# A change to a kernel

A Trainium2 kernel in raw Bass. Each change is traced through the code before it is run; then its result is given, and at the end why.

## The inputs

From the reference program:

~~~python
kernel_name = 'mk_macaron_d2_jaxref_r4_fb6e44'
~~~

The reference program's inputs, by name, type and shape:

~~~text
L0_attn_x: float32 [4, 1024, 256]
L0_attn_W_attn: float32 [768, 256]
L0_attn_W_proj: float32 [256, 256]
L0_ffn_kernel: float32 [256, 256]
L0_ffn_bias: float32 [256]
L0_ffn_a: float32 [256, 16]
L0_ffn_b: float32 [16, 256]
L1_attn_W_qkv: float32 [768, 256]
L1_attn_W_out: float32 [256, 256]
L1_attn_b_out: float32 [256]
L1_ffn_r1_w: float32 [128, 262]
L1_ffn_r1_b: float32 [128]
L1_ffn_r2_w: float32 [32, 128]
L1_ffn_w_up: float32 [32, 1024, 256]
L1_ffn_w_down: float32 [32, 256, 512]
L1_ffn_a_up: float32 [16, 256, 256]
L1_ffn_a_down: float32 [16, 256, 128]
~~~

## The kernel

This version passes the check below. Parts that the changes do not touch are left out, as marked.

~~~python
import collections
import itertools
from contextlib import ExitStack
import concourse.bass as bass
from concourse import mybir
ALU = mybir.AluOpType
ACT = mybir.ActivationFunctionType
F32 = mybir.dt.float32
BF16 = mybir.dt.bfloat16
I32 = mybir.dt.int32
AX_X = mybir.AxisListType.X
RMAX = bass.bass_isa.ReduceOp.max
P = 128
BATCH, SEQ, C = 4, 1024, 256
TOKENS = BATCH * SEQ
TILES = TOKENS // P
# ... lines 17 to 23 left out
class Stage:
    def __init__(self, nc, name):
        self.nc, self.name, self.ctx, self.sems = nc, name, ExitStack(), []
    def sb(self, name, shape, dt=F32):
        return self.ctx.enter_context(self.nc.sbuf_tensor(f"{self.name}_{name}", shape, dt))
    def sem(self, name):
        self.sems.append(self.nc.alloc_semaphore(name=f"{self.name}_{name}"))
        return self.sems[-1]
# ... lines 32 to 35 left out
class Chain:
    def __init__(self, eng, sem):
        self.eng, self.sem, self.base, self.n = eng, sem, 0, 0
    def link(self, ins):
        ins.then_inc(self.sem, 1)
        self.n += 1
        self.eng.wait_ge(self.sem, self.base + self.n)
    def enter(self, turn, per):
        self.outer, self.per = self.base + self.n, per
        self.base, self.n = turn * per + self.outer, 0
    def leave(self, turns):
        assert self.n == self.per, (self.n, self.per)
        self.base, self.n = self.outer + turns * self.per, 0
# ... lines 49 to 59 left out
    chain.link(nc.vector.scalar_tensor_tensor(out=tmp, in0=tmp, scalar=0.25, in1=tmp, op0=ALU.mult, op1=ALU.mult))
# ... lines 61 to 76 left out
def first_ffn(nc, s, o, w_dram, b_dram, a_dram, lora_b_dram, x_dram):
    st = Stage(nc, "ffn1")
    sb, sem = st.sb, st.sem
# ... lines 80 to 97 left out
    full, taken = banks.full, banks.taken
# ... lines 99 to 108 left out
    with nc.Block(no_gpsimd_drain=True) as block:
        @block.sync
        def _(sp):
# ... lines 112 to 116 left out
            for g in range(1, GROUPS):
                sp.dma_start(s.x[:, GT * g:GT * g + GT, :], x_view[g]).then_inc(x_in[g], 16)
                if g == 1:
                    sp.dma_start(bias_raw[:], b_dram.rearrange("(o c) -> o c", o=1).broadcast_to([P, C])).then_inc(bias_in, 16)
        @block.gpsimd
        def _(pool):
# ... lines 123 to 126 left out
            nc.gpsimd.affine_select(out=s.ident[:], in_=s.ident[:], compare_op=ALU.not_equal, fill=1.0,
                                    base=0, pattern=[[-1, P]], channel_multiplier=1).then_inc(ident_made, 1)
            chain.link(nc.gpsimd.memset(mask_f[:], 0.0))
            for level in range(7):
                n, size, at = 64 >> level, 4 << level, P - (P >> level)
                for half in range(2):
                    v = mask_f[:, half * P + at:half * P + at + n]
                    chain.link(nc.gpsimd.affine_select(out=v, in_=v, compare_op=ALU.is_ge, fill=MASKED,
                                                       base=half * P - size + 1, pattern=[[-size, n]],
                                                       channel_multiplier=1))
            for half in range(2):
                v = mask_f[:, half * P + P - 1:half * P + P]
                nc.gpsimd.affine_select(out=v, in_=v, compare_op=ALU.is_ge, fill=MASKED, base=half * P - 2 * P + 1,
                                        pattern=[[0, 1]], channel_multiplier=1).then_inc(mask_made, 1)
# ... lines 141 to 146 left out
            chain.link(nc.gpsimd.affine_select(out=o.tail_count[:, BT - 1:BT], in_=o.tail_count[:, BT - 1:BT],
                                               compare_op=ALU.is_ge, fill=2.0, base=P - 2, pattern=[[0, 1]],
                                               channel_multiplier=-1))
            chain.link(nc.gpsimd.affine_select(out=o.head_sum[:], in_=o.head_sum[:], compare_op=ALU.is_ge, fill=0.0,
                                               base=0, pattern=[[-HD, HEADS // CC]], channel_multiplier=1))
            chain.link(nc.gpsimd.affine_select(out=o.head_sum[:], in_=o.head_sum[:], compare_op=ALU.is_ge, fill=0.0,
                                               base=HD - 1, pattern=[[HD, HEADS // CC]], channel_multiplier=-1))
# ... lines 154 to 166 left out
            def bias(g):
# ... lines 168 to 170 left out
                nc.gpsimd.tensor_tensor(xg, xg, s.ffn_bias[:].rearrange("p (o c) -> p o c", o=1)
                                        .broadcast_to([P, GT, C]), ALU.add).then_inc(biased, 1)
# ... lines 173 to 184 left out
        def _(v):
# ... lines 186 to 214 left out
            nc.vector.tensor_copy(top_row[:], top[:].broadcast_to([1, P])).then_inc(top_made, 1)
# ... lines 216 to 258 left out
        def _(pe):
# ... lines 260 to 297 left out
        def _(act):
# ... lines 299 to 333 left out
HEADS, HD = 16, 16
QUAD = 4
# ... lines 336 to 347 left out
        self.bank, self.n, self.per = bank, n, per
# ... lines 349 to 352 left out
class Banks:
    def __init__(self, st):
        self.full = [st.sem(f"bank{b}_full") for b in range(8)]
        self.taken = [st.sem(f"bank{b}_taken") for b in range(8)]
        self.per = [0] * 8
    def start(self, eng):
        for count in self.full + self.taken:
            eng.sem_inc(count, 1)
# ... lines 361 to 371 left out
    sb = o.st.sb
# ... lines 373 to 387 left out
    at = (b * SC + j) * n
    return o.v_aug[:, at:at + n].rearrange("p (h d) -> p h d", d=HD + 1)
def load_quad(sp, o, n, k_hat, q_hat, landed):
    b, q = n // QUADS, n % QUADS
    rows = slice(q * QUAD * HD, (q + 1) * QUAD * HD)
    for i, part in enumerate(K_PARTS):
        sp.dma_start(k_hat[i * HD:(i + 1) * HD], o.k_parts[b, part, rows].rearrange("(h d) t -> d h t", d=HD)).then_inc(landed, 16)
    for i, part in enumerate(Q_PARTS):
        sp.dma_start(q_hat[i * HD:(i + 1) * HD], o.q_parts[b, part, rows].rearrange("(h d) t -> d h t", d=HD)).then_inc(landed, 16)
def attention_front(nc, s, o, wqkv_dram):
    st = Stage(nc, "attnf")
    sb, sem = st.sb, st.sem
# ... lines 400 to 413 left out
    full, taken = banks.full, banks.taken
# ... lines 415 to 438 left out
        sem(n) for n in ("w_in", "dve", "pool_chain", "normed", "tails_made", "sets_made"))
# ... lines 440 to 443 left out
    with nc.Block(no_gpsimd_drain=True) as block:
        @block.sync
        def _(sp):
            banks.start(sp)
            sp.dma_start(w[:], wqkv_dram.rearrange("(k p) f -> p k f", p=P)).then_inc(w_in, 16)
            for b in range(BATCH):
# ... lines 450 to 457 left out
                last = u_vt[b, BT // 2 - 1]
# ... lines 459 to 470 left out
        def _(pool):
# ... lines 472 to 487 left out
        def _(v):
# ... lines 489 to 520 left out
            def split(b, x, uses, parts, out_sem, done):
# ... lines 522 to 526 left out
                nc.vector.tensor_copy(parts[:, 0], x).then_inc(done, 1)
                v.wait_ge(done, NPART * b + 1)
                chain.link(nc.vector.tensor_tensor(r, x, parts[:, 0], ALU.subtract))
                nc.vector.tensor_copy(parts[:, 1], r).then_inc(done, 1)
                v.wait_ge(done, NPART * b + 2)
                nc.vector.tensor_tensor(parts[:, 2], r, parts[:, 1], ALU.subtract).then_inc(done, 1)
                v.wait_ge(done, NPART * b + 3)
# ... lines 534 to 563 left out
        def _(pe):
# ... lines 565 to 620 left out
        def _(act):
# ... lines 622 to 659 left out
def attention_main(nc, s, o, wproj_dram, router_drams):
    st = Stage(nc, "attnm")
    sb, sem = st.sb, st.sem
# ... lines 663 to 675 left out
    on = tail_v
# ... lines 677 to 680 left out
    A_TILES = [(0, 1), (2, 3), (4,), (5,), (6,), (7,)]
# ... lines 682 to 684 left out
        at = {}
# ... lines 686 to 693 left out
        at = backs()
# ... lines 695 to 714 left out
    full, taken = banks.full, banks.taken
# ... lines 716 to 739 left out
        sem(n) for n in ("dve", "probs_used", "m_split", "tl_ready", "tail_exp", "weighted", "tailv_made", "on_made", "ones_made"))
# ... lines 741 to 744 left out
    with nc.Block(no_gpsimd_drain=True) as block:
        @block.sync
        def _(sp):
# ... lines 748 to 774 left out
        def _(pool):
# ... lines 776 to 793 left out
        def _(v):
            chain = Chain(v, dve)
            def highest(n, h, t):
                u, tiles = u_a[n, h, t], A_TILES[t]
# ... lines 798 to 823 left out
            def weigh(b):
                z = b % 2
                v.wait_ge(tail_exp, b + 1)
                nc.vector.tensor_tensor(tail_p[:, z], tail_p[:, z], o.tail_count[:].rearrange("p (t o) -> p t o", o=1)
                                        .broadcast_to([P, BT, HEADS]), ALU.mult).then_inc(weighted, 1)
# ... lines 829 to 870 left out
        def _(pe):
# ... lines 872 to 972 left out
        def _(act):
# ... lines 974 to 1024 left out
EXPERTS, INTER, GROUPS_A, A_INTER = 32, 512, 16, 128
CAP = int(1.25 * TOKENS / EXPERTS)
SLOTS = EXPERTS * CAP
SCALE_A = 0.05
HIDDEN = C // 2
STATS = 5
PAIRS = (INTER + A_INTER) // P
EQ = 4
# ... lines 1033 to 1039 stand in the diff
PARTS = P // HALF
PT = TILES // PARTS
COLS = PT * P
HIGH = [4 ** k for k in range(6, -1, -1)]
LOW = [4 ** k for k in range(7, -1, -1)]
ROUNDS = len(HIGH) + len(LOW)
FETCH = [(0, 4), (1, 2), (3,)]
TAIL = EQ
SIDE, HOTS = 4, 8
class RouterSetup:
    def __init__(self, st, s, drams):
        self.s, self.drams = s, drams
        self.loaded, self.pool_chain = st.sem("loaded"), st.sem("router_chain")
        self.mean_w = st.sb("mean_w", [P, HIDDEN])
        self.ints = st.sb("ints", [P, P], I32)
        self.mine = st.sb("mine", [P, P], F32)
    def load(self, sp):
        s, loaded, mean_w = self.s, self.loaded, self.mean_w
        r1_dram, r1s_dram, mean_dram, r1b_dram, r2_dram = self.drams
        sp.dma_start(s.r1[:], r1_dram.rearrange("(k p) h -> p k h", p=P)).then_inc(loaded, 16)
        sp.dma_start(s.r1s[:], r1s_dram).then_inc(loaded, 16)
        sp.dma_start(mean_w[:], mean_dram.rearrange("(o h) -> o h", o=1).broadcast_to([P, HIDDEN])).then_inc(loaded, 16)
        sp.dma_start(s.r1b[:], r1b_dram.rearrange("(h o) -> h o", o=1)).then_inc(loaded, 16)
        sp.dma_start(s.r2[:], r2_dram).then_inc(loaded, 16)
    def constants(self, nc, pool):
        s, ints, pool_chain = self.s, self.ints, self.pool_chain
        chain = Chain(pool, pool_chain)
        at = 0
        for out, pattern, base, step in ((s.e_down, [[-1, EXPERTS]], EXPERTS, 0),
                                         (s.tile_no, [[1, 2 * TILES]], 0, 0), (s.row_no, [[0, 1]], 1, 1)):
            n = pattern[0][1]
# ... lines 1071 to 1078 stand in the diff
        chain.link(nc.gpsimd.tensor_copy(s.same_e[:].rearrange("p (j e) -> p j e", e=HALF), self.mine[:, 0:HALF].rearrange(
            "p (o e) -> p o e", o=1).broadcast_to([P, PARTS, HALF])))
        chain.link(nc.gpsimd.tensor_copy(s.fold[:], s.ident[:, 0:VALUES * HALF]))
        for j in range(1, P // (VALUES * HALF)):
            chain.link(nc.gpsimd.tensor_tensor(s.fold[:], s.fold[:], s.ident[:, VALUES * HALF * j:VALUES * HALF * (j + 1)], ALU.add))
        chain.link(nc.gpsimd.iota(ints[:, 0:P], [[1, P]], base=1, channel_multiplier=0))
        chain.link(nc.gpsimd.tensor_copy(self.mine[:], ints[:, 0:P]))
# ... lines 1086 to 1091 left out
        chain.link(nc.gpsimd.iota(ints[:, at:at + 4], [[1, 4]], base=0, channel_multiplier=0))
        chain.link(nc.gpsimd.tensor_copy(s.tries_no[:], ints[:, at:at + 4]))
        chain.link(nc.gpsimd.memset(s.may_under[:, 0:1], float(CAP - TOKENS) / PARTS))
        chain.link(nc.gpsimd.memset(s.may_under[:, 1:2], float(2 * CAP - TOKENS - TOKENS // 2) / PARTS))
        chain.link(nc.gpsimd.memset(s.may_under[:, 2:3], float(2 * CAP - TOKENS) / PARTS))
        chain.link(nc.gpsimd.memset(s.limit[:, 0:1], float(TOKENS - CAP)))
        chain.link(nc.gpsimd.memset(s.limit[:, 1:3], float(TOKENS - 2 * CAP)))
    def fold_mean(self, nc, v):
        s, loaded, mean_w = self.s, self.loaded, self.mean_w
        v.wait_ge(loaded, 80)
# ... lines 1102 to 1104 left out
def alloc_moe(nc, s):
    sb = nc.alloc_sbuf_tensor
    s.r1 = sb("r1", [P, CC, HIDDEN], F32)
    s.r1s = sb("r1s", [STATS, HIDDEN], F32)
    s.r1b = sb("r1b", [HIDDEN, 1], F32)
    s.r2 = sb("r2", [HIDDEN, EXPERTS], F32)
# ... lines 1111 to 1117 stand in the diff
    s.twice_b = sb("twice_b", [P, P], BF16)
    s.half = sb("half", [P, TILES], F32)
    s.tiny = sb("tiny", [P, 1], F32)
    s.tries_no = sb("tries_no", [P, 4], F32)
    s.may_under = sb("may_under", [P, 3], F32)
    s.limit = sb("limit", [P, 3], F32)
    s.fold = sb("fold", [P, VALUES * HALF], F32)
    s.xn_rows = nc.dram_tensor("xn_rows", (TOKENS, ROW), F32, kind="Internal").ap()
    s.x_sum = nc.dram_tensor("x_sum", (TOKENS + SPARE, C), F32, kind="Internal").ap()
class Moe:
    def __init__(self, nc, s, name, up_dram, down_dram, aup_dram, adown_dram, out=None):
# ... lines 1129 to 1138 left out
        self.of_pick = st.sb("of_pick", [P, QUADS_E, ST_TILES, 2])
        self.gather_i = st.sb("gather_i", [P, SLOT_TILES], I32)
        self.scatter_i = st.sb("scatter_i", [P, QUADS_E * 2 * ST_TILES], I32)
        self.up_in, self.down_in = ([st.sem(f"{n}_in{k}") for k in range(EQ)] for n in ("up", "down"))
        self.a_up_in, self.a_down_in = ([st.sem(f"a_{n}_in{k}") for k in range(EQ // 2)] for n in ("up", "down"))
        self.x_kept = st.sem("x_kept")
        self.total = s.x_sum if out is None else out
    def make_choices(self, nc, s):
# ... lines 1147 to 1151 left out
        self.choices = [Choice(nc, s, self, 0)]
        self.choices.append(Choice(nc, s, self, 1, self.choices[0]))
        self.xg = st.sb("xg", [P, 2, ST_TILES, ROW])
        self.x_in = [[st.sem(f"x_in{q}_{i}") for i in range(len(FETCH))] for q in range(2)]
        self.rows = s.xn_rows
    def gather(self, pool, quad):
        q = quad % 2
        for i, tiles in enumerate(FETCH):
            for k in tiles:
                at = quad * ST_TILES + k
                pool.indirect_dma_start(self.xg[:, q, k, :], None, self.rows,
                                        bass.IndirectOffsetOnAxis(ap=self.gather_i[:, at:at + 1], axis=0),
                                        bounds_check=TOKENS - 1, oob_is_err=True).then_inc(self.x_in[q][i], 16)
    def load_up(self, sp, e, k):
        sp.dma_start(self.w_up[k][:], self.drams[0][bass.ds(e, 1)].rearrange("o p c j -> (o p) c j")).then_inc(self.up_in[k], 16)
    def load_down(self, sp, e, k):
        sp.dma_start(self.w_down[k][:], self.drams[1][bass.ds(e, 1)].rearrange("o p c j -> (o p) c j")).then_inc(self.down_in[k], 16)
    def load_a_up(self, sp, g, k):
        sp.dma_start(self.a_up[k][:], self.drams[2][bass.ds(g, 1)].rearrange("o p c j -> (o p) c j")).then_inc(self.a_up_in[k], 16)
    def load_a_down(self, sp, g, k):
        sp.dma_start(self.a_down[k][:], self.drams[3][bass.ds(g, 1)].rearrange("o p j -> (o p) j")).then_inc(self.a_down_in[k], 16)
class Choice:
    def __init__(self, nc, s, m, half, earlier=None):
        self.nc, self.s, self.m, self.half = nc, s, m, half
        st, name = m.st, f"c{half}_"
        def sb(n, shape, dt=F32):
            return st.sb(name + n, shape, dt)
        self.score, self.above = sb("score", [P, COLS]), sb("above", [P, COLS])
        if earlier is None:
# ... lines 1181 to 1187 left out
        self.steps, self.level, self.quota, self.one = (sb(n, [P, 1]) for n in ("steps", "level", "quota", "one"))
        self.count, self.base = sb("count", [P, 2]), sb("base", [P, 2])
        self.pos = sb("pos", [P, 2, TILES], BF16)
        self.by_place = sb("by_place", [P, CAP])
        self.quads = QUADS_E // 2
        self.tiles = SLOT_TILES // 2
# ... lines 1194 to 1200 stand in the diff
            st.sem(name + n) for n in (
                "scored", "score_turned", "score_copied", "halved", "high_made", "low_made", "tried", "parted", "counted", "signed",
                "totaled", "tied", "offset", "placed", "place_turned", "pos_made", "valued", "hot_made", "slotted", "copied", "listed",
                "rows_known", "slots_made", "dve"))
        self.bank, self.score_bank = 4, 6 + half
    def of_half(self, rows):
        return rows[:, :, HALF * self.half:HALF * (self.half + 1)]
    def bind(self, v):
        self.chain = Chain(v, self.dve)
    def scores(self, v, missed, prob, groups=range(PT)):
        for g in groups:
            tiles = slice(g, TILES, PT)
            self.nc.vector.scalar_tensor_tensor(
                out=self.above[:, g * P:(g + 1) * P].rearrange("p (j e) -> p j e", e=HALF), in0=self.of_half(missed)[:, tiles],
                scalar=4.0, in1=self.of_half(prob)[:, tiles], op0=ALU.mult, op1=ALU.add).then_inc(self.scored, 1)
    def halves(self, v):
        nc = self.nc
        v.wait_ge(self.score_copied, 1)
        bits = self.score[:].bitcast(I32)
        nc.vector.memset(self.one[:], 1.0)
        nc.vector.tensor_scalar(self.n_above[:].bitcast(I32), bits, 16, None, ALU.arith_shift_right).then_inc(self.halved, 1)
        nc.vector.tensor_scalar(self.n_equal[:].bitcast(I32), bits, 0xFFFF, None, ALU.bitwise_and).then_inc(self.halved, 1)
# ... lines 1223 to 1246 left out
    def decide(self, v, k, split):
# ... lines 1248 to 1254 left out
        nc.vector.scalar_tensor_tensor(out=self.tries[:], in0=self.steps[:].broadcast_to([P, 4]), scalar=float((HIGH + LOW)[k]),
                                       in1=self.ahead[:], op0=ALU.mult, op1=ALU.add).then_inc(self.tried, 1)
    def ties(self, v):
# ... lines 1258 to 1260 left out
        nc.vector.tensor_scalar(self.above[:], self.score[:], self.level[:], None, ALU.is_gt, ALU.add, accum_out=self.count[:, 0:1])
        nc.vector.tensor_scalar(self.equal[:], self.score[:], self.level[:], None, ALU.is_equal, ALU.add,
                                accum_out=self.count[:, 1:2]).then_inc(self.tied, 1)
    def scan(self, v, i):
        nc, s = self.nc, self.s
        if i == 0:
            v.wait_ge(self.offset, 1)
            nc.vector.tensor_scalar(self.quota[:], s.ps[:, self.bank, 4:5], -1.0, float(CAP), ALU.mult, ALU.add)
            self.chain.link(nc.vector.tensor_copy(self.base[:], s.ps[:, self.bank, 6:8]))
        ones = self.one[:].broadcast_to([P, COLS])
        out, of = ((self.n_above, self.above), (self.n_equal, self.equal))[i]
        self.chain.link(nc.vector.tensor_tensor_scan(out[:], ones, of[:], self.base[:, i:i + 1], ALU.mult, ALU.add))
# ... lines 1273 to 1292 left out
    def hots(self, v, n):
# ... lines 1294 to 1297 left out
        self.nc.vector.tensor_tensor(
            self.m.hot[:, i, t // SIDE:(t + HOTS) // SIDE], self.m.place_no[:].rearrange("p (o n) q -> p o n q", o=1).broadcast_to(shape),
            self.pos[:, i, t:t + HOTS].rearrange("p (b o q) -> p b o q", o=1, q=SIDE).broadcast_to(shape),
            ALU.is_equal).then_inc(self.hot_made, 1)
    def lists(self, v):
        nc, s, m, chain = self.nc, self.s, self.m, self.chain
        of_pick = m.of_pick[:, self.quads * self.half:self.quads * (self.half + 1)]
        gather_i = m.gather_i[:, self.tiles * self.half:self.tiles * (self.half + 1)]
        scatter_i = m.scatter_i[:, 2 * self.tiles * self.half:2 * self.tiles * (self.half + 1)]
        held, token, added, spare = self.held, self.token, self.added, self.spare
        v.wait_ge(self.listed, 1)
        by_quad = held[:].rearrange("p n (q k) -> p n q k", k=ST_TILES)
# ... lines 1310 to 1316 left out
        of_quad = token[:].rearrange("p (q k) -> p q k", k=ST_TILES)
        first, second = of_pick[:, :, :, 0], of_pick[:, :, :, 1]
        chain.link(nc.vector.scalar_tensor_tensor(out=token[:], in0=held[:, 0], scalar=float(P), in1=held[:, 1],
                                                  op0=ALU.mult, op1=ALU.add))
        chain.link(nc.vector.tensor_scalar(second, of_quad, float(TOKENS), None, ALU.is_gt))
        chain.link(nc.vector.scalar_tensor_tensor(out=of_quad, in0=second, scalar=-float(TOKENS), in1=of_quad,
                                                  op0=ALU.mult, op1=ALU.add))
        nc.vector.tensor_scalar(gather_i, token[:], -1.0, 0.0, ALU.add, ALU.max).then_inc(self.rows_known, 1)
# ... lines 1325 to 1339 stand in the diff
    def lows(self, pool):
        pool.wait_ge(self.halved, 2)
        self.nc.gpsimd.tensor_scalar(self.equal[:], self.n_equal[:].bitcast(I32), 0.5, None, ALU.add).then_inc(self.low_made, 1)
    def values(self, pool):
        nc, s, m = self.nc, self.s, self.m
        for i in range(2):
            mine, out = self.of_half(m.pick[i]), m.value[:, i, self.half]
            nc.gpsimd.tensor_tensor(out[:, :, 0:HALF], mine, s.tile_no[:, i * TILES:(i + 1) * TILES].rearrange(
                "p (t o) -> p t o", o=1).broadcast_to([P, TILES, HALF]), ALU.mult)
# ... lines 1349 to 1353 left out
    def highs(self, act):
        act.wait_ge(self.halved, 2)
        self.nc.scalar.activation(self.score[:], self.n_above[:].bitcast(I32), ACT.Copy, bias=0.5).then_inc(self.high_made, 1)
# ... lines 1357 to 1374 left out
    def total(self, pe, k, split):
# ... lines 1376 to 1394 left out
    def offsets(self, pe):
        nc, s = self.nc, self.s
        pe.wait_ge(self.tied, 1)
        nc.tensor.matmul(s.ps[:, self.bank, 4:5], s.same_e[:], self.count[:, 0:1], start=True, stop=True)
        nc.tensor.matmul(s.ps[:, self.bank, 6:8], s.before_e[:], self.count[:], start=True, stop=True).then_inc(self.offset, 1)
# ... lines 1400 to 1405 left out
    def table(self, pe, k):
        pe.wait_ge(self.pos_made, 2)
        pe.wait_ge(self.hot_made, k + 1)
        last = 2 * TILES - 1
        for n in range(k * HOTS, (k + 1) * HOTS):
            i, t = divmod(n, TILES)
            rows = slice(t % 4 * VALUES * HALF, (t % 4 + 1) * VALUES * HALF)
# ... lines 1413 to 1423 left out
class RouterFront:
    RING = 3
    def __init__(self, nc, st, s, m):
        self.nc, self.s, self.m = nc, s, m
        sb, sem = st.sb, st.sem
# ... lines 1429 to 1444 left out
        self.full, self.taken = banks.full, banks.taken
    def store(self, sp, g):
        sp.wait_ge(self.var_made, g + 1)
        sp.dma_start(self.total_view[g], self.s.x[:, GT * g:GT * g + GT, :]).then_inc(self.m.x_kept, 16)
        sp.wait_ge(self.normed, g + 1)
        sp.dma_start(self.rows_view[g], self.xn[:, g % self.RING]).then_inc(self.rows_out[g % self.RING], 16)
    def stored(self, sp):
# ... lines 1452 to 1485 left out
    def extremes(self, v, g):
# ... lines 1487 to 1489 left out
        rows = self.xn[:, g % self.RING]
# ... lines 1491 to 1507 left out
    def count(self, act, g, ks):
        act.wait_ge(self.near_made, g + 1)
        if g >= 3:
            act.wait_ge(self.full[self.u_s[g - 3].bank], self.u_s[g - 3].after(0))
        for k in ks:
            ins = self.nc.scalar.activation(self.size[:, g % 2, k, :], self.near[:, g % 2, k, :], ACT.Sign,
                                            accum_out=self.stat[:, g % 3, k, 4:5])
            if k == GT - 1:
                ins.then_inc(self.counted, 1)
# ... lines 1517 to 1559 left out
        for before in (self.u_x[g, 0], self.u_x[g, 1], self.u_s[g]):
# ... lines 1561 to 1577 left out
        elif what in ("turn_s", "hidden", "logits"):
            {"turn_s": self.u_s, "hidden": self.u_h, "logits": self.u_l}[what][g] = use()
class Picks:
    STEPS = 11
    def __init__(self, nc, s, m, chain, tiles):
        self.nc, self.s, self.m, self.chain, self.tiles = nc, s, m, chain, tiles
        self.key = m.key[:, tiles]
    def step(self, n, made=None):
        nc, m, tiles, key = self.nc, self.m, self.tiles, self.key
        prob, pick1, pick2 = (of[:, tiles] for of in (m.prob, *m.pick))
        many = tiles.stop - tiles.start
# ... lines 1589 to 1591 left out
        down = self.s.e_down[:].rearrange("p (o e) -> p o e", o=1).broadcast_to([P, many, EXPERTS])
# ... lines 1593 to 1618 left out
PICKED = slice(0, TILES - 2 * GT)
def ffn_router(nc, s, name, m):
# ... lines 1621 to 1625 left out
    sem = st.sem
# ... lines 1627 to 1629 left out
    full, taken = banks.full, banks.taken
# ... lines 1631 to 1644 left out
    with nc.Block(no_gpsimd_drain=True) as block:
        @block.sync
        def _(sp):
# ... lines 1648 to 1652 left out
        def _(pool):
            def bias(g):
                pool.wait_ge(normed, g + 1)
                xg = s.x[:, GT * g:GT * g + GT, :]
                nc.gpsimd.tensor_tensor(xg, xg, s.ffn_bias[:].rearrange("p (o c) -> p o c", o=1)
                                        .broadcast_to([P, GT, C]), ALU.add).then_inc(biased, 1)
# ... lines 1659 to 1671 left out
        def _(v):
# ... lines 1673 to 1700 left out
            for tiles, last in ((slice(0, 4 * GT), 3), (slice(4 * GT, PICKED.stop), GROUPS - 3)):
                picks = Picks(nc, s, m, chain, tiles)
                v.wait_ge(taken[r.u_l[last].bank], r.u_l[last].after(0))
# ... lines 1704 to 1706 left out
        def _(pe):
# ... lines 1708 to 1736 left out
        def _(act):
# ... lines 1738 to 1771 left out
def route(nc, s, st, m, room):
    sb, sem = st.sb, st.sem
    prob, (pick1, pick2) = m.prob, m.pick
    first, second = m.choices
    key, col, done, rest = m.key, m.col, PICKED, slice(PICKED.stop, TILES)
    share, ints = room[:, 0:TILES * (ROW - C)], room[:, TILES * (ROW - C):TILES * (ROW - C) + CAP].bitcast(I32)
# ... lines 1778 to 1780 left out
        sem(n) for n in ("dve", "exped", "zeroed", "shared", "shares_out", "cleared", "counted"))
    share_view = s.xn_rows[:, C:ROW].rearrange("(t p) i -> p t i", p=P)
    def sync(sp):
        for k in range(EQ):
            m.load_up(sp, k, k)
            if k == EQ - 1:
                sp.wait_ge(second.scored, PT)
# ... lines 1788 to 1796 left out
    def gpsimd(pool):
        nc.gpsimd.iota(ints[:], [[1, CAP]], base=1, channel_multiplier=0).then_inc(counted, 1)
# ... lines 1799 to 1809 left out
    def scalar(act):
        nc.scalar.activation(prob[:, done], key[:, done], ACT.Exp).then_inc(exped, 1)
# ... lines 1812 to 1833 left out
    def vector(v):
        chain = Chain(v, dve)
        first.bind(v)
        def per_expert(c):
            return c.rearrange("p (t o) -> p t o", o=1).broadcast_to([P, TILES, EXPERTS])
        total, exp2, m1, m2 = (col[:, i, :] for i in (1, 3, 5, 6))
        def missed(choice):
            nc.vector.scalar_tensor_tensor(out=choice.of_half(key), in0=choice.of_half(pick1), scalar=-1.0,
                                           in1=choice.of_half(pick2), op0=ALU.add, op1=ALU.add)
        def shares(choice):
            chain.link(nc.vector.tensor_tensor(choice.of_half(prob), choice.of_half(prob), total.rearrange(
                "p (t o) -> p t o", o=1).broadcast_to([P, TILES, HALF]), ALU.mult))
# ... lines 1846 to 1850 left out
        nc.vector.tensor_reduce(total[:, done], prob[:, done], AX_X, ALU.add)
        v.wait_ge(exped, 2)
        v.wait_ge(m.picked, 1)
        chain.link(nc.vector.tensor_reduce(total[:, rest], prob[:, rest], AX_X, ALU.add))
        chain.link(nc.vector.reciprocal(total, total))
# ... lines 1856 to 1858 left out
        def beside(k):
            if k == 3:
                missed(second)
            elif k == 4:
                shares(second)
            elif 5 <= k < 5 + PT:
                second.scores(v, key, prob, [k - 5])
            elif k == 9:
                v.wait_ge(exped, 3)
                nc.vector.tensor_scalar(m1, total, unit[:], None, ALU.mult)
                chain.link(nc.vector.tensor_tensor(m2, total, exp2, ALU.mult))
            elif k == 10:
                chain.link(nc.vector.tensor_tensor(total, m1, m2, ALU.add))
            elif k == 11:
                chain.link(nc.vector.reciprocal(total, total))
            elif k == 12:
                chain.link(nc.vector.tensor_scalar(total, total, 0.5, None, ALU.mult))
            elif k == 13:
                v.wait_ge(cleared, 1)
                nc.vector.tensor_tensor(share[:, :, 0], m1, total, ALU.mult)
                nc.vector.tensor_tensor(share[:, :, 1], m2, total, ALU.mult).then_inc(shared, 1)
# ... lines 1880 to 1897 left out
def experts(nc, s, st, m, y):
    sb, sem = st.sb, st.sem
    w_up, w_down, a_up, a_down = m.w_up, m.w_down, m.a_up, m.a_down
    up_in, down_in, a_up_in, a_down_in = m.up_in, m.down_in, m.a_up_in, m.a_down_in
    of_pick, scatter_i, total, x_kept, xg, x_in = m.of_pick, m.scatter_i, m.total, m.x_kept, m.xg, m.x_in
    QE = EQ * CAP
    TURNS = EXPERTS // (2 * EQ)
    picked = sb("picked", [P, 2, ST_TILES, 2])
    weight = sb("weight", [P, 2, ST_TILES])
    xgT = sb("xgT", [P, 2, CC, QE])
    gate = sb("gate", [P, PAIRS, CAP])
    HELD = [0, 1, 2, 3, 4, 0, 1, 2]
    h = sb("h", [P, EQ + 1, PAIRS, CAP])
    y_out = sem("y_out")
    y_free = [sem(f"y_free{q}") for q in range(2)]
    silu, chosen, weighed = sem("silu"), sem("chosen"), sem("weighed")
    banks = Banks(st)
    full, taken = banks.full, banks.taken
    ORDER = []
    for n in range(2 * EQ):
        if n == 0:
            ORDER += [("x", 0, 0)]
            for i in range(PAIRS):
# ... lines 1921 to 1927 stand in the diff
        if n % EQ == EQ - 1:
            ORDER += [("tails", n // EQ, None)]
        ORDER += [("down", n, None)]
    u_up, u_down, u_x, u_tails, ring, pairs = {}, {}, {}, {}, 0, 0
    for what, n, i in ORDER:
# ... lines 1933 to 1935 left out
        elif what == "down":
            u_down[n] = banks.use(5)
# ... lines 1938 to 1943 left out
    X_OF = [next(i for i, tiles in enumerate(FETCH) if k in tiles) for k in range(EQ)]
    late = m.choices[1]
# ... lines 1946 to 1950 left out
    def with_steps():
        orders, at = [], 0
        for t in range(TURNS // 2):
            order = []
            for what, n, i in ORDER:
                order.append((what, n, i))
                searching = at < len(STEPS) and STEPS[at][0] in ("halves", "decide")
                if what == "up" and i in (0, 3) or what == "down" and not searching:
# ... lines 1959 to 1965 left out
    def sync(sp):
        banks.start(sp)
        for q in range(2):
            sp.sem_inc(y_free[q], 1)
        def turn(t, last):
            def reached(u):
                value = u.after(t)
                return value if isinstance(t, int) else sp.to_reg(value)
            up = [reached(u_up[n, INTER // P - 1]) for n in range(2 * EQ)]
            a_up = [reached(u_up[n, PAIRS - 1]) for n in range(1, 2 * EQ, 2)]
            down = [reached(u_down[n]) for n in range(EQ - 1, 2 * EQ, EQ)]
            def next_up(n):
                if n < 2 * EQ and not (last and n >= EQ):
                    sp.wait_ge(full[u_up[n, INTER // P - 1].bank], up[n])
                    m.load_up(sp, t * 2 * EQ + n + EQ, n % EQ)
# ... lines 1981 to 1999 stand in the diff
            turn(t, False)
        turn(TURNS - 1, True)
    def gpsimd(pool):
        def gather(quad):
            q = quad % 2
            if quad >= 2:
                for i in range(len(FETCH)):
                    pool.wait_ge(taken[u_x[q, i].bank], u_x[q, i].after(quad // 2 - 1))
# ... lines 2008 to 2060 stand in the diff
            pe.wait_ge(x_in[q][i], 16 * len(tiles) * t + 16 * len(tiles))
            pe.wait_ge(taken[u.bank], u.before(t))
            for k, tile in enumerate(tiles):
                for c in range(CC):
                    at = (k * CC + c) * P
                    ins = nc.tensor.transpose(s.ps[:, u.bank, at:at + P], xg[:, q, tile, c * P:(c + 1) * P], s.ident[:])
# ... lines 2067 to 2088 left out
        def down(t, n):
            q, k, u = n // EQ, n % EQ, u_down[n]
# ... lines 2091 to 2098 left out
        def tails(t, q):
# ... lines 2100 to 2103 left out
            for i in range(PAIRS):
                last = u_up[EQ * q + EQ - 1, i]
                pe.wait_ge(taken[last.bank], last.after(t))
                for k in range(EQ):
                    rows = slice((CAP - P) * k, (CAP - P) * (k + 1))
                    ins = nc.tensor.matmul(s.ps[rows, u.bank, 0:C], h[:, HELD[EQ * q + k], i, P:CAP], down_weight(k, i),
                                           start=(i == 0), stop=(i == PAIRS - 1), skip_group_check=True)
            ins.then_inc(full[u.bank], 1)
        def choose(step, k):
            if step == "decide":
                late.total(pe, k, False)
            elif step == "scan" and k == 0:
                late.offsets(pe)
            elif step == "position" and k == 0:
                late.turn_places(pe)
            elif step == "hots" and k > 0:
                late.table(pe, k - 1)
            elif step == "table":
                late.table(pe, 2 * TILES // HOTS - 1)
            elif step == "lists":
                late.turn_table(pe)
# ... lines 2125 to 2140 left out
    def scalar(act):
# ... lines 2142 to 2145 left out
        def copy_x(t, q, i):
            u, tiles = u_x[q, i], FETCH[i]
# ... lines 2148 to 2156 left out
        def weigh(t, q, tile):
            u = u_tails[q] if tile == TAIL else u_down[EQ * q + tile]
            act.wait_ge(full[u.bank], u.after(t))
            if tile == 0:
                act.wait_ge(y_free[q], t + 1)
# ... lines 2162 to 2187 left out
    def vector(v):
        late.bind(v)
        def weights(t, q):
            for i, tiles in enumerate(FETCH):
                v.wait_ge(x_in[q][i], 16 * len(tiles) * t + 16 * len(tiles))
# ... lines 2193 to 2238 left out
def dispatch(nc, s, name, m):
# ... lines 2240 to 2242 left out
    with nc.Block(no_gpsimd_drain=True) as block:
        @block.sync
        def _(sp):
# ... lines 2246 to 2248 left out
        def _(pool):
# ... lines 2250 to 2252 left out
        def _(pe):
# ... lines 2254 to 2256 left out
        def _(act):
# ... lines 2258 to 2260 left out
        def _(v):
# ... lines 2262 to 2265 left out
def linear_router(nc, s, name, m, wqk_dram, wv_dram, wout_dram, bout_dram):
    st = Stage(nc, name)
    sb, sem = st.sb, st.sem
    RING = 4
# ... lines 2270 to 2284 left out
    full, taken = banks.full, banks.taken
    w_in, vo_in, var_made, rstd_made, dve, ones_made = (
        sem(n) for n in ("w_in", "vo_in", "var_made", "rstd_made", "dve", "ones_made"))
# ... lines 2288 to 2341 left out
    with nc.Block(no_gpsimd_drain=True) as block:
        @block.sync
        def _(sp):
            banks.start(sp)
            for g in range(GROUPS):
                sp.dma_start(s.x[:, GT * g:GT * g + GT, :], x_view[g]).then_inc(x_in[g], 16)
                if g == 1:
# ... lines 2349 to 2351 left out
                    sp.dma_start(bias[:], bout_dram.rearrange("(o c) -> o c", o=1).broadcast_to([P, C])).then_inc(w_in, 16)
# ... lines 2353 to 2356 left out
        def _(pool):
# ... lines 2358 to 2361 left out
            def add_bias(b):
                pool.wait_ge(normed, BG * b + BG)
                xb = s.x[:, b * BT:(b + 1) * BT, :]
                nc.gpsimd.tensor_tensor(xb, xb, bias[:].rearrange("p (o c) -> p o c", o=1)
                                        .broadcast_to([P, BT, C]), ALU.add).then_inc(biased, 1)
# ... lines 2367 to 2382 left out
        def _(v):
# ... lines 2384 to 2422 left out
            late = Picks(nc, s, m, chain, slice(4 * GT, PICKED.stop))
# ... lines 2424 to 2478 left out
        def _(pe):
# ... lines 2480 to 2507 left out
            def accumulate(b, k):
# ... lines 2509 to 2519 left out
                else:
                    pe.sem_inc(used, 1)
# ... lines 2522 to 2581 left out
        def _(act):
# ... lines 2583 to 2690 left out
~~~

## The check

Each version is built for the chip and then run in the instruction-level simulator with its race detector on. The run must end, and the outputs must be finite and agree with the reference within bounds. A version can fail by a data race, a semaphore race, a deadlock, NaN or inf, wrong values, a read of memory that it has not written, or a refusal by the build. The simulator fills memory that was never written with NaN and refuses most reads of bytes that still belong to an earlier tile.

## Change 1, to the kernel above

~~~diff
--- before.py
+++ after.py
@@ -1033,7 +1033,7 @@
 ST_TILES = EQ * CAP // P
 SLOT_TILES = SLOTS // P
 ROW = C + 16
-SPARE = ST_TILES * P
+SPARE = 2 * ST_TILES * P
 QUADS_E = EXPERTS // EQ
 VALUES = 2
 HALF = EXPERTS // 2
@@ -1071,8 +1071,12 @@
             chain.link(nc.gpsimd.iota(ints[:, at:at + n], pattern, base=base, channel_multiplier=step))
             chain.link(nc.gpsimd.tensor_copy(out[:], ints[:, at:at + n]))
             at += n
-        chain.link(nc.gpsimd.iota(ints[:, at:at + ST_TILES], [[P, ST_TILES]], base=TOKENS + 1, channel_multiplier=1))
-        chain.link(nc.gpsimd.tensor_copy(s.spare_no[:], ints[:, at:at + ST_TILES]))
+        many = QUADS_E // 2 * 2 * ST_TILES
+        for n in range(QUADS_E // 4):
+            first = n * many // (QUADS_E // 4)
+            chain.link(nc.gpsimd.iota(ints[:, first:first + 4 * ST_TILES], [[ST_TILES * P, 2], [0, 2], [P, ST_TILES]], base=TOKENS + 1,
+                                      channel_multiplier=1))
+        chain.link(nc.gpsimd.tensor_copy(s.spare_no[:], ints[:, 0:many]))
         chain.link(nc.gpsimd.tensor_copy(self.mine[:, 0:HALF], s.ident[:, 0:HALF]))
         for j in range(1, PARTS):
             chain.link(nc.gpsimd.tensor_tensor(self.mine[:, 0:HALF], self.mine[:, 0:HALF], s.ident[:, HALF * j:HALF * (j + 1)], ALU.add))
@@ -1111,7 +1115,7 @@
     s.e_down = sb("e_down", [P, EXPERTS], F32)
     s.tile_no = sb("tile_no", [P, 2 * TILES], F32)
     s.row_no = sb("row_no", [P, 1], F32)
-    s.spare_no = sb("spare_no", [P, ST_TILES], F32)
+    s.spare_no = sb("spare_no", [P, QUADS_E // 2 * 2 * ST_TILES], F32)
     s.same_e = sb("same_e", [P, P], F32)
     s.before_e = sb("before_e", [P, P], F32)
     s.same_b = sb("same_b", [P, P], BF16)
@@ -1194,7 +1198,6 @@
         self.held = sb("held", [P, VALUES, self.tiles])
         self.token = sb("token", [P, self.tiles])
         self.added, self.spare = (sb(n, [P, self.quads, 2, ST_TILES]) for n in ("added", "spare"))
-        self.of_any, self.whole = sb("of_any", [P, self.quads, ST_TILES]), sb("whole", [P, self.quads, ST_TILES], I32)
         (self.scored, self.score_turned, self.score_copied, self.halved, self.high_made, self.low_made, self.tried, self.parted,
          self.counted, self.signed, self.totaled, self.tied, self.offset, self.placed, self.place_turned, self.pos_made,
          self.valued, self.hot_made, self.slotted, self.copied, self.listed, self.rows_known, self.slots_made, self.dve) = (
@@ -1325,15 +1328,9 @@
         nc.vector.tensor_scalar(first, second, -1.0, 1.0, ALU.mult, ALU.add)
         chain.link(nc.vector.tensor_tensor(added[:, :, 1], of_quad, second, ALU.mult))
         chain.link(nc.vector.tensor_tensor(added[:, :, 0], of_quad, added[:, :, 1], ALU.subtract))
-        spare_no = s.spare_no[:].rearrange("p (o k) -> p o k", o=1).broadcast_to([P, self.quads, ST_TILES])
-        chain.link(nc.vector.scalar_tensor_tensor(out=self.of_any[:], in0=of_quad, scalar=0.0, in1=spare_no,
-                                                  op0=ALU.is_equal, op1=ALU.mult))
-        nc.vector.scalar_tensor_tensor(out=self.whole[:], in0=of_quad, scalar=-1.0, in1=self.of_any[:],
-                                       op0=ALU.add, op1=ALU.add)
-        spare_no = s.spare_no[:].rearrange("p (o k) -> p o k", o=1).broadcast_to([P, 2 * self.quads, ST_TILES])
         chain.link(nc.vector.scalar_tensor_tensor(
-            out=spare[:].rearrange("p q i k -> p (q i) k"), in0=added[:].rearrange("p q i k -> p (q i) k"), scalar=0.0,
-            in1=spare_no, op0=ALU.is_equal, op1=ALU.mult))
+            out=spare[:].rearrange("p q i k -> p (q i k)"), in0=added[:].rearrange("p q i k -> p (q i k)"), scalar=0.0,
+            in1=s.spare_no[:], op0=ALU.is_equal, op1=ALU.mult))
         nc.vector.scalar_tensor_tensor(
             out=scatter_i, in0=added[:].rearrange("p q i k -> p (q i k)"), scalar=-1.0,
             in1=spare[:].rearrange("p q i k -> p (q i k)"), op0=ALU.add, op1=ALU.add).then_inc(self.slots_made, 1)
@@ -1921,7 +1918,7 @@
                 ORDER += [("up", 0, i)]
                 if i in (1, 3):
                     ORDER += [("x", 0, (i + 1) // 2)]
-        if n == 1:
+        if n == 2:
             ORDER += [("x", 1, i) for i in range(len(FETCH))]
         if n + 1 < 2 * EQ:
             ORDER += [("up", n + 1, i) for i in range(PAIRS)]
@@ -1981,19 +1978,19 @@
                     if n % 2:
                         sp.wait_ge(full[u_up[n, PAIRS - 1].bank], a_up[n // 2])
                         m.load_a_up(sp, t * EQ + n // 2 + EQ // 2, n % EQ // 2)
+            def next_down(q, k):
+                m.load_down(sp, t * 2 * EQ + EQ * q + k, k)
+                if k % 2 == 0:
+                    m.load_a_down(sp, t * EQ + q * EQ // 2 + k // 2, k // 2)
             for q in range(2):
-                if last and q == 1:
-                    break
-                first = 0 if q == 0 else EQ + 2
-                for n in range(first, EQ * q + EQ):
-                    next_up(n)
-                sp.wait_ge(full[u_down[EQ * q + EQ - 1].bank], down[q])
+                loaded = isinstance(t, int) and t == 0 and q == 0
                 for k in range(EQ):
-                    m.load_down(sp, t * 2 * EQ + EQ * q + EQ + k, k)
-                    if k % 2 == 0:
-                        m.load_a_down(sp, t * EQ + (q + 1) * EQ // 2 + k // 2, k // 2)
-                    if q == 0 and k % 2:
-                        next_up(EQ + k // 2)
+                    next_up(EQ * q + k)
+                    if k + 1 < EQ and not loaded:
+                        next_down(q, k + 1)
+                if not (last and q == 1):
+                    sp.wait_ge(full[u_down[EQ * q + EQ - 1].bank], down[q])
+                    next_down(q + 1, 0)
         for t in range(TURNS // 2):
             turn(t, False)
         with sp.Fori(TURNS // 2, TURNS - 1) as t:
@@ -2008,53 +2005,56 @@
                 pool.wait_ge(chosen, quad - 1)
             m.gather(pool, quad)
         stored = itertools.count(1)
-        def add(quad):
+        def store(quad, i, tiles):
             q, t = quad % 2, quad // 2
-            choice, at = m.choices[quad // late.quads], quad % late.quads
-            whole = [choice.whole[:, at, k:k + 1] for k in range(EQ)]
-            first, second = ([scatter_i[:, (quad * 2 + i) * ST_TILES + k:(quad * 2 + i) * ST_TILES + k + 1]
-                              for k in range(ST_TILES)] for i in range(2))
-            def store(k, rows):
+            for k in tiles:
                 u = u_tails[q] if k == TAIL else u_down[EQ * q + k]
+                at = (quad * 2 + i) * ST_TILES + k
                 pool.wait_ge(taken[u.bank], u.after(t))
-                nc.gpsimd.indirect_dma_start(total, bass.IndirectOffsetOnAxis(ap=rows, axis=0),
+                nc.gpsimd.indirect_dma_start(total, bass.IndirectOffsetOnAxis(ap=scatter_i[:, at:at + 1], axis=0),
                                              y[:, q, k, :], None, bounds_check=TOKENS + SPARE - 1, oob_is_err=True,
                                              compute_op=ALU.add).then_inc(y_out, 16)
-                return next(stored)
-            def landed(n):
-                if n > 0:
-                    pool.wait_ge(y_out, 16 * n)
-            done = add.done
-            landed(done)
-            if quad > 0:
-                pool.sem_inc(y_free[1 - q], 1)
-            if quad < QUADS_E - 1:
-                for rows in (first, second):
-                    for k in range(ST_TILES):
-                        done = store(k, rows[k])
-                    if rows is first:
-                        landed(done)
-            else:
-                for k in range(EQ - 1):
-                    done = store(k, whole[k])
-                    landed(done)
-                for rows in (first, second):
-                    for k in (TAIL, EQ - 1):
-                        done = store(k, rows[k])
-                    if rows is first:
-                        landed(done)
-            add.done = done
-        add.done = 0
+                done = next(stored)
+            return done
         gather(1)
         late.lows(pool)
         pool.wait_ge(x_kept, 16 * GROUPS)
-        for quad in range(QUADS_E):
+        gather(2)
+        done = 0
+        for quad in range(QUADS_E - 2):
+            one, other = (0, 1) if quad % 2 == 0 else (1, 0)
+            store(quad, one, range(EQ - 1))
+            if quad > 0:
+                pool.wait_ge(y_out, 16 * done)
+                pool.sem_inc(y_free[1 - quad % 2], 1)
+            done = store(quad, one, (TAIL, EQ - 1))
+            if quad == 0:
+                gather(3)
+            elif quad == QUADS_E // 2:
+                gather(quad + 2)
+            pool.wait_ge(y_out, 16 * done)
+            done = store(quad, other, range(ST_TILES))
             if quad + 2 == QUADS_E // 2:
                 pool.wait_ge(late.slots_made, 1)
-            if quad + 2 < QUADS_E:
                 gather(quad + 2)
-            add(quad)
-        pool.wait_ge(y_out, 16 * add.done)
+                gather(quad + 3)
+            elif quad == QUADS_E // 2:
+                gather(quad + 3)
+        a, b = QUADS_E - 2, QUADS_E - 1
+        done = store(a, 0, (0, 1))
+        pool.wait_ge(y_out, 16 * done)
+        pool.sem_inc(y_free[1], 1)
+        done = store(a, 1, (0, 1))
+        pool.wait_ge(y_out, 16 * done)
+        done = store(a, 0, (2, TAIL, 3))
+        pool.wait_ge(y_out, 16 * done)
+        store(a, 1, (2, TAIL, 3))
+        done = store(b, 1, (0, 1))
+        pool.wait_ge(y_out, 16 * done)
+        done = store(b, 0, (0, 1, 2, TAIL, 3))
+        pool.wait_ge(y_out, 16 * done)
+        done = store(b, 1, (2, TAIL, 3))
+        pool.wait_ge(y_out, 16 * done)
     def tensor(pe):
         def turn_x(t, q, i):
             u, tiles = u_x[q, i], FETCH[i]
~~~

### Trace

**Step 1. The hunks in order.**
1. `SPARE`: 640 to 1280, so `x_sum` grows to 5376 rows and the scatter bound follows.
2. `constants`: `spare_no` is filled by two iotas into `ints[:, 0:40]`.
3. `s.spare_no`: [P, 5] to [P, 40].
4. `Choice`: `of_any` and `whole` are removed.
5. `lists`: two vector instructions are removed, and `spare` is computed flat.
6. `ORDER`: the `("x", 1, i)` entries move from n = 1 to n = 2.
7. `sync.turn`: `w_down` and `a_down` loads are spread between the `next_up` calls.
8. `gpsimd`: some gathers move, `add` becomes `store`, and the waits on `y_out` and increments of `y_free` move.

**Step 2. Constants.** CAP = 160, ST_TILES = 5, QUADS_E = 8, TURNS = 4. `many` = 4·2·5 = 40. `first` is 0, then 20. Each iota fills 2·2·5 = 20 columns. Values start at 4097, with +640 for odd quads, +0 for either `i`, and +128 per tile. `ints` is 128 wide, and `chain.link` waits after each write and after the copies out of the columns being overwritten. After the subtraction of 1, the largest row is 4097+640+512+127-1 = 5375 = TOKENS+SPARE-1. In bounds. The iota has three free dimensions with a zero step; the Trainium skill does not say that this is illegal on GPSIMD.

**Step 3. `lists`.** `added` and `spare` flatten to [P, 40], matching `s.spare_no[:]`. Both halves of `added` are linked before `spare` reads them, and `spare` is linked before `scatter_i`. The only printed reader of `whole` was the removed `add`. `slots_made` still follows the last write.

**Step 4. ORDER.** Does x of quad parity 1 still precede its use? At n = 2 the x entries come before `up 3`; `up 4` is appended at n = 3. They do. The bank ring and the copy code are left out; the bank values are derived from ORDER.

**Step 5. Weight loads.** Can a load overwrite a live `w_down[k]`, or arrive in a cycle?
- t=0, q=0: `loaded` is true, so only `next_up(0..3)` run. Then the wait on down 3, then `next_down(1, 0)` loads expert 4.
- t=0, q=1: `next_up(4)`, `next_down(1,1)`, and so on to `next_down(1,3)`; then the wait on down 7 and `next_down(2,0)`, which is expert 8 with a_down index 4.
- t=2 in the Fori: the same as t=0, q=1, for both q.
- t=3: q=0 loads experts 25 to 27 and then 28; q=1 loads 29 to 31 and stops.

Every overwrite follows the wait on the previous quad's last down, and tails are issued before that down. For progress, `down 1` needs a load gated on `up 0` only. `down 3` and the tails need one gated on `up 2`. `up 4` needs the `w_up[0]` issued by `next_up(0)`. No cycle exists.

**Step 6. Gathers.** The calls are 1, 2, 3 (in quad 0), 4 and 5 (quad 2), 6 and 7 (quad 4); quad 0 is gathered in unprinted code. `gather(3)` waits for the turn-0 transposes of parity 1 and `chosen` >= 2, neither of which needs the Pool again. At quad 2, `slots_made` is awaited before 4 and 5, and `y_free[1]` has already been raised for quad 3, so the remaining late steps can finish. No hang shows here.

**Step 7. `y_free` counts.** Each starts at 1. Quads 1, 3, 5 raise `y_free[0]` to 4; quads 2, 4 and the tail raise `y_free[1]` to 4. `act.wait_ge(y_free[q], t + 1)` needs 4 at t = 3. The counts agree.

**Step 8. Rows of `x_sum`.** Do overlapping accumulates touch the same rows? Quad 0 ends with i=1, and quad 1 begins with i=1. By the evident one-first, one-second pick per token, real rows are disjoint for a fixed `i`; spare rows differ by quad parity. Quad 1 ends with i=0 and quad 2 begins with i=0. Quad 2 reuses quad 0's spare rows, intended to follow the wait inside quad 1. Changes of `i` have waits between them. By rows the plan works, provided that the waits mean what they are meant to.

**Step 9. What each `y_out` wait proves.** Quad 0 issues 3, then 2, then waits 80 with five issued: exact. It then issues five with i=1, so `done` = 10. Quad 1 runs `store(quad, one, range(EQ - 1))`, issuing DMAs 11, 12 and 13 on the same `y_out`. Only then does it run `pool.wait_ge(y_out, 16 * done)` with value 160. The return of that `store` is discarded, so `done` stays at 10.

Are DMAs 6 to 10 known to be complete before 11 to 13 are issued? The Pool waits only on `taken[...]` there, raised on the compute side, and possibly inside `gather(3)`; none covers `y_out`. So up to eight DMAs are in flight on one semaphore, with up to 208 increments available for a threshold of 160.

Could same-queue issue order close this? The Trainium skill's DMA page, "Why a DMA increments its semaphore by 16 and not by 1", says no. Each of 16 engines posts its own +1 on finishing. With two DMAs in flight on one semaphore, a later one's early completions can fill the count of an earlier one. Thus 160 can be reached with an engine's share of DMA 10 missing and a share of DMA 11 present.

The next line is `pool.sem_inc(y_free[1 - quad % 2], 1)`. It lets the scalar engine overwrite `y[:, 0]` for quad 2, while quad 0's store may still be reading it. Nothing between the wait and that increment closes the gap.

**Step 10. Repetition and the old form.** Quad 2 has `done` = 20 and waits 320 with 23 issued; quad 5 has `done` = 50 and waits 800 with 53 issued. The old `add` called `landed(done)` before issuing any store of the new quad, so every `y_out` threshold equalled the number issued. The change loses that property. In the tail, each wait follows the last issued store: 6,0,(0,1) gives 62 issued and a wait of 992. Those waits, and the one before `other`, are exact.

**Step 11. Weighing.** Addresses, shapes, loads and gathers close on the printed lines. The standing fault is the wait at quads 1 to 5, which increments of several unordered DMAs can meet. It is a property of the instruction order rather than of values, so a detector of ambiguous waits should meet it at quad 1. The possible overwrite of `y` comes only after that wait. The reservation is that the simulator might treat one Pool queue as first-in first-out, in which case the version would run clean. The forecast is a semaphore race on `y_out`.

Verdict before the run: it fails with a semaphore race (chance of passing: 33 in 100).

### Result

The version failed with a semaphore race.

~~~text
SemaphoreRace: Pool (I-10337) waits for semaphore $176 moe1e_y_out >= 160, which can be met by Pool (I-10307) (incremented it to 96), Pool (I-10311) (incremented it to 112), Pool (I-10315) (incremented it to 128), Pool (I-10319) (incremented it to 144), Pool (I-10323) (incremented it to 160) and also by Pool (I-10319) (incremented it to 144), Pool (I-10323) (incremented it to 160), Pool (I-10327) (incremented it to 176), Pool (I-10331) (incremented it to 192), Pool (I-10335) (incremented it to 208): on hardware the wait may pass after either.
~~~

## Trying a fix

Step 9 found this fault. In quad 1 `y_out >= 160` counts DMAs 6 to 10, which reach 96 to 160; its three stores already issued add 176, 192 and 208. The waits of quads 2 to 5 repeat it. The `other` stores need their own semaphore, which keeps the early stores.

~~~diff
--- before.py
+++ after.py
@@ -1907,4 +1907,5 @@
     h = sb("h", [P, EQ + 1, PAIRS, CAP])
     y_out = sem("y_out")
+    y_rest = sem("y_rest")
     y_free = [sem(f"y_free{q}") for q in range(2)]
     silu, chosen, weighed = sem("silu"), sem("chosen"), sem("weighed")
@@ -2005,6 +2006,6 @@
                 pool.wait_ge(chosen, quad - 1)
             m.gather(pool, quad)
-        stored = itertools.count(1)
-        def store(quad, i, tiles):
+        outs, stored = (y_out, y_rest), [itertools.count(1) for _ in range(2)]
+        def store(quad, i, tiles, side=0):
             q, t = quad % 2, quad // 2
             for k in tiles:
@@ -2014,6 +2015,6 @@
                 nc.gpsimd.indirect_dma_start(total, bass.IndirectOffsetOnAxis(ap=scatter_i[:, at:at + 1], axis=0),
                                              y[:, q, k, :], None, bounds_check=TOKENS + SPARE - 1, oob_is_err=True,
-                                             compute_op=ALU.add).then_inc(y_out, 16)
-                done = next(stored)
+                                             compute_op=ALU.add).then_inc(outs[side], 16)
+                done = next(stored[side])
             return done
         gather(1)
@@ -2026,5 +2027,5 @@
             store(quad, one, range(EQ - 1))
             if quad > 0:
-                pool.wait_ge(y_out, 16 * done)
+                pool.wait_ge(y_rest, 16 * rest)
                 pool.sem_inc(y_free[1 - quad % 2], 1)
             done = store(quad, one, (TAIL, EQ - 1))
@@ -2034,5 +2035,5 @@
                 gather(quad + 2)
             pool.wait_ge(y_out, 16 * done)
-            done = store(quad, other, range(ST_TILES))
+            rest = store(quad, other, range(ST_TILES), 1)
             if quad + 2 == QUADS_E // 2:
                 pool.wait_ge(late.slots_made, 1)
@@ -2043,4 +2044,5 @@
         a, b = QUADS_E - 2, QUADS_E - 1
         done = store(a, 0, (0, 1))
+        pool.wait_ge(y_rest, 16 * rest)
         pool.wait_ge(y_out, 16 * done)
         pool.sem_inc(y_free[1], 1)
~~~

Every wait now equals all that was issued on its semaphore: quad 1 awaits 80 on `y_rest`, then 160 on `y_out`. The tail awaits 480 on `y_rest` and 512 on `y_out`; the stores number 30 and 50, 80 in all. One more semaphore is taken. The main risk is a fault the first message hid, in rows of `x_sum` shared by stores in flight or in the later gathers; the printed order shows none, so passing is likely. Chance of passing: 80 in 100.

The patched version passed the check.

The run confirms that the split closes the race: the waits on `y_rest` and `y_out` ask for all that was issued on each. The patched version was not run on a chip. The patch cures the fault and gives up one more semaphore; the three early stores stay before the wait. No second fault appeared, and no other printed wait on `y_out` needs mending.

## Why change 1 failed

The deciding rule: with several DMAs in flight on one semaphore, an increment that a wait does not count is safe only if it is ordered after that wait, or after the increments that the wait counts. The early stores were ordered after neither, since nothing orders DMAs across engines; the Trainium skill's DMA page gives one increment per engine. Before the change, `landed(done)` stood ahead of every store of the new quad. A chip could be harmed (not run): ScalarE might rewrite `y` while one engine still reads it.

The trace in hindsight. The forecast of a semaphore race on `y_out` was right. Step 9 decided it, and step 10 recounts correctly: 320 with 23 issued, 800 with 53, and 992 with 62 in the tail. One remark in step 9 is wrong: `gather(3)` runs in quad 0 before DMAs 6 to 10 are issued, so its waits do not stand between those DMAs and 11 to 13. The conclusion does not rest on it. The result settles step 11's doubt whether the checker treats the Pool queue as first-in first-out: it does not for completions. Step 2 left open whether the zero-step iota is accepted, and steps 4, 5, 6 and 8 leaned on unprinted matter (such as the bank ring and the disjoint picks). The patched version leaves those parts alone and passes, so no fault showed there in the simulator.

To carry over. When DMA issues are moved ahead of a wait on their shared semaphore, compare the threshold with everything issued by then; if more is issued than the wait counts, and the later increments are not ordered after the counted ones, give the later DMAs a semaphore of their own or put the wait back ahead of them.
